# A change to a kernel

A Trainium2 kernel in raw Bass. Each change is traced through the code before it is run; then its result is given, and at the end why.

## The inputs

From the reference program:

~~~python
kernel_name = 'mk_cond_resid_d4_seqx_r4_b0f486'
~~~

The reference program's inputs, by name, type and shape:

~~~text
x: float32 [4, 512, 256]
cond_1024: float32 [4, 256]
L0_cond_w_q: float32 [256, 256]
L0_cond_b_q: float32 [256]
L0_cond_w_k: float32 [256, 256]
L0_cond_b_k: float32 [256]
L0_cond_w_v: float32 [256, 256]
L0_cond_b_v: float32 [256]
L0_cond_w_o: float32 [256, 256]
L0_cond_b_o: float32 [256]
L0_cond_w_f1: float32 [256, 1024]
L0_cond_b_f1: float32 [1024]
L0_cond_w_f2: float32 [1024, 256]
L0_cond_b_f2: float32 [256]
L0_cond_w_ada: float32 [256, 1536]
L0_cond_b_ada: float32 [1536]
L1_cond_W_z: float32 [256, 256]
L1_cond_U_z: float32 [256, 256]
L1_cond_C_z: float32 [256, 256]
L1_cond_b_z: float32 [256]
L1_cond_W_r: float32 [256, 256]
L1_cond_U_r: float32 [256, 256]
L1_cond_C_r: float32 [256, 256]
L1_cond_b_r: float32 [256]
L1_cond_W: float32 [256, 256]
L1_cond_U: float32 [256, 256]
L1_cond_C: float32 [256, 256]
L1_cond_b: float32 [256]
L2_cond_W_router: float32 [8, 512]
L2_cond_router_bias: float32 [8]
L2_cond_s_w1: float32 [2, 512, 256]
L2_cond_s_w3: float32 [2, 512, 256]
L2_cond_s_w2: float32 [2, 256, 512]
L2_cond_r_w1: float32 [8, 256, 256]
L2_cond_r_w2: float32 [8, 256, 256]
L3_cond_gate_w: float32 [768, 4]
L3_cond_gate_b: float32 [4]
L3_cond_time_w: float32 [256, 8]
L3_cond_time_b: float32 [8]
L3_cond_ew1: float32 [4, 256, 1024]
L3_cond_eb1: float32 [4, 1024]
L3_cond_ew2: float32 [4, 1024, 256]
L3_cond_eb2: float32 [4, 256]
L3_cond_sw1: float32 [256, 1024]
L3_cond_sb1: float32 [1024]
L3_cond_sw2: float32 [1024, 256]
L3_cond_sb2: float32 [256]
~~~

## The kernel

This version passes the check below. Parts that the changes do not touch are left out, as marked.

~~~python
import math
from contextlib import ExitStack
import concourse.bass as bass
from concourse import mybir
import numpy as np
ALU = mybir.AluOpType
# ... lines 7 to 12 stand in the diff
B, S, D = 4, 512, 256
NT = S // P
H = 16
HD = D // H
# ... lines 17 to 19 left out
MAX_TANH = float(np.float32(1.0 - 1e-5))
ATANH_MAX = float(np.arctanh(np.float64(np.float32(1.0 - 1e-5))))
# ... lines 22 to 25 left out
Q_SLOTS = ((0, 0, 1, 2), (0, 4, 1, 1), (1, 2, 1, 2), (1, 6, 1, 1), (2, 5, 2, 2))
K_SLOTS = ((0, 0, 2, 2), (0, 5, 1, 1), (1, 1, 2, 2), (1, 7, 1, 1), (2, 4, 2, 2))
L0_DVE_STEPS = 206
# ... lines 29 to 34 stand in the diff
            return ctx.enter_context(nc.sbuf_tensor(name, shape, dt))
        def sem(name):
            return ctx.enter_context(nc.semaphore(name))
        X = sb("x_tokens", [P, B * NT, D])
# ... lines 39 to 50 left out
        U = sb("u", [P, NT, D])
# ... lines 52 to 56 left out
        PT = sb("qk_parts", [P, 3, 2 * H, HD], BF16)
        ST = sb("qk_stack", [P, 2 * H, SLOTS, HD], BF16)
        QKT = sb("qk_t", [P, 2 * H, S], BF16)
# ... lines 60 to 63 left out
        PR = sb("probs", [P, 4, 2, S])
        OT = QKV[:].rearrange("p j h d -> p (j h d)")[:, 0:4 * S].rearrange("p (g t) -> p g t", g=4)
        OV = U[:].rearrange("p j (h d) -> p j h d", h=H)
        AT = sb("tangent", [P, NT, D])
        HB = PR[:].rearrange("p m c t -> p m (c t)")
        HTR = ST[:].rearrange("p h s d -> p (h s d)").bitcast(F32).rearrange("p (j f) -> p j f", j=2)
        BS = sb("bn", [P, NT, 6])
# ... lines 71 to 81 left out
        PS = ctx.enter_context(nc.psum_tensor("ps", [P, 8, 512], F32))
        loads, cond_in = sem("loads"), sem("cond_in")
        cond_ready, ada_mm, ada_done = sem("cond_ready"), sem("ada_mm"), sem("ada_done")
        dve_step, act_step = sem("dve_step"), sem("act_step")
        cols_ready, cols_done = sem("cols_ready"), sem("cols_done")
        u_ready, u_turned, u_copied, u_ss = sem("u_ready"), sem("u_turned"), sem("u_copied"), sem("u_ss")
        qkv_mm, qkv_out, qkv_sq, sq_summed = sem("qkv_mm"), sem("qkv_out"), sem("qkv_sq"), sem("sq_summed")
        stacked, stack_turned = sem("stacked"), sem("stack_turned")
        stack_copied_v, stack_copied_a = sem("stack_copied_v"), sem("stack_copied_a")
        scores_mm, probs_ready, pv_mm = sem("scores_mm"), sem("probs_ready"), sem("pv_mm")
        o_copied, o_turned, o_out, o_sq = sem("o_copied"), sem("o_turned"), sem("o_out"), sem("o_sq")
        attn_in, attn_turned, attn_copied = sem("attn_in"), sem("attn_turned"), sem("attn_copied")
        attn_mm, attn_out, attn_ss = sem("attn_mm"), sem("attn_out"), sem("attn_ss")
        h_mm, h_out, h_ss, h_turned, h_copied, ff_mm = (
            sem("h_mm"), sem("h_out"), sem("h_ss"), sem("h_turned"), sem("h_copied"), sem("ff_mm"))
        x_out, x_turned, x_copied = sem("x_out"), sem("x_turned"), sem("x_copied")
        def bank(n, a=0, z=512):
            return PS[:, n, a:z]
        def bank_bf(n):
            return PS[:, n, :].bitcast(BF16)
# ... lines 102 to 105 left out
        with nc.Block() as block:
            @block.sync
            def _(sp):
                sp.dma_start(cond[:], cond_t.rearrange("(k p) b -> p k b", p=P)).then_inc(cond_in, 16)
                sp.dma_start(W_ada, w_ada.rearrange("(k p) n -> p k n", p=P)).then_inc(cond_in, 16)
                sp.dma_start(X[:], x.rearrange("b (j p) d -> p (b j) d", p=P)).then_inc(loads, 16)
                for dst, src in ((Wqkv, w_qkv), (Wo, w_o), (F1, w_f1), (F2, w_f2)):
                    sp.dma_start(dst[:], src.rearrange("(k p) n -> p k n", p=P)).then_inc(loads, 16)
                for dst, src in ((bias_qkv, b_qkv), (bias_o, b_o), (bias_f1, b_f1), (bias_f2, b_f2), (bias_ada, b_ada)):
                    n = src.shape[0]
                    sp.dma_start(dst[:, 0:n], src.rearrange("(a n) -> a n", a=1).broadcast_to([P, n])).then_inc(loads, 16)
            @block.tensor
            def _(pe):
# ... lines 119 to 131 left out
                with pe.Fori(0, B) as i:
                    def turn(src, ready, ready_at, copied, copied_at, turned, b0):
                        for j in range(NT):
# ... lines 135 to 139 left out
                            mm.then_inc(turned, 1)
# ... lines 141 to 172 left out
                    def weighted(n):
# ... lines 174 to 177 left out
                        for q in range(4):
                            mm = pe.matmul(PS[32 * q:32 * q + 32, 6 + hg % 2, :], VP[:, kt, hg * 4 + q, :],
                                           PR[:, (2 * n + q // 2) % 4, q % 2, :], start=(kt == 0), stop=(kt == 3),
                                           skip_group_check=True)
# ... lines 182 to 227 left out
            def _(act):
                act.preload_act_table_set("natural_log_exp_and_others")
                with act.Fori(0, B) as i:
# ... lines 231 to 234 left out
                    def rsqrt(dst, src, tmp):
                        arrive()
                        act.activation(tmp, src, ACT.Ln).then_inc(act_step, 1)
                        step[0] += 1
                        act.wait_ge(act_step, i * ACT_STEPS + step[0])
                        act.activation(dst, tmp, ACT.Exp, scale=-0.5).then_inc(cols_done, 1)
                    def norm_and_turn(r, b0):
# ... lines 242 to 246 left out
                        for j in range(NT):
# ... lines 248 to 250 left out
                            act.activation(JKA[:], U[:, j, :], ACT.Square, accum_out=C[:, 7, j:j + 1]).then_inc(u_ss, 1)
# ... lines 252 to 313 left out
            def _(dve):
# ... lines 315 to 330 left out
                with dve.Fori(0, B) as i:
                    step, col, done = [0], [0], [0]
                    def link(ins):
                        step[0] += 1
                        ins.then_inc(dve_step, 1)
                        dve.wait_ge(dve_step, i * DVE_STEPS + step[0])
                    def ask(ins):
                        col[0] += 1
                        ins.then_inc(cols_ready, 1)
                        dve.wait_ge(cols_ready, i * COLS + col[0])
                    def answered():
                        done[0] += 1
                        dve.wait_ge(cols_done, i * COLS + done[0])
# ... lines 344 to 350 left out
                    def norm(r, src, scale, shift):
                        mean, var = MV[:, 0, :], MV[:, 1, :]
                        for j in range(NT):
                            ins = dve.bn_stats(BS[:, j, :], src(j))
# ... lines 355 to 433 left out
                    for j in range(NT):
# ... lines 435 to 445 left out
                        for half, copies in ((0, Q_SLOTS), (1, K_SLOTS)):
                            hs = slice(half * H, half * H + H)
                            for part, first, slot_step, n in copies:
                                dst = ST[:, hs, first:first + slot_step * (n - 1) + 1:slot_step, :]
                                src = PT[:, part, hs, :].unsqueeze(2).broadcast_to([P, H, n, HD])
                                dve.tensor_copy(dst, src).then_inc(stacked, 1)
# ... lines 452 to 487 left out
                    def mobius(r, src, gain, out):
                        dve.wait_ge(attn_ss, i * NT * 4 + r * NT * 2 + NT)
                        clamp(9, 10, 10)
                        for j in range(NT):
# ... lines 492 to 494 left out
                            link(dve.scalar_tensor_tensor(JKV[:], src(j), 1.0, AT[:, j, :], ALU.mult, ALU.mult,
# ... lines 496 to 515 left out
                        for j in range(NT):
                            link(dve.tensor_scalar(AT[:, j, :], AT[:, j, :], C[:, 5, j:j + 1], None, ALU.mult))
                            link(dve.scalar_tensor_tensor(out[:, j, :], src(j), C[:, 4, j:j + 1], AT[:, j, :],
# ... lines 519 to 521 left out
                    for j in range(NT):
                        dve.wait_ge(h_mm, i * NT + j + 1)
                        for n in range(2):
                            dve.scalar_tensor_tensor(HB[:, j, n * 512:n * 512 + 512], bank(2 * (j % 2) + n),
# ... lines 526 to 535 left out
                        dve.tensor_tensor(X2[:, j, :], X2[:, j, :], x_in(j), ALU.add).then_inc(x_out, 1)
                    for j in range(NT):
                        dve.wait_ge(x_turned, i * NT + j + 1)
# ... lines 539 to 551 stand in the diff
        Cv = sb("c_v_sb", [P, 2, 3 * D])
        cond = sb("cond_v", [P, 2, B])
        bias = sb("gru_bias", [B, 3 * D])
# ... lines 555 to 579 stand in the diff
            @block.sync
            def _(sp):
# ... lines 582 to 589 stand in the diff
                for n, (a, z) in enumerate(((0, 512), (512, 768))):
# ... lines 591 to 610 stand in the diff
                        for m in range(2):
# ... lines 612 to 631 stand in the diff
                with act.Fori(0, S // N) as i:
                    for s in range(N):
                        half, t = s // CH, s % CH
                        act.wait_ge(r_mm, i * N + s + 1)
                        act.activation(G[:, 1, :, :], gate(half, 1)[:, t, :, :], ACT.Sigmoid).then_inc(r_ready, 1)
# ... lines 637 to 675 stand in the diff
                        dve.wait_ge(ra_ready, at)
# ... lines 677 to 700 stand in the diff
    one = t[1]
    for n in range(2):
        link(dve.tensor_reduce(m, scores, AX.X, ALU.max))
# ... lines 704 to 706 left out
        link(dve.tensor_tensor(one, t[0], over(m), ALU.is_equal))
        if n == 0:
            link(dve.tensor_copy(picked, one))
# ... lines 710 to 729 stand in the diff
        bias = sb("router_bias_sb", [P, NE])
        rank = sb("rank", [P, NE])
        SIG = sb("router_scores", [P, T, NE])
# ... lines 733 to 735 left out
        T1 = sb("router_t1", [P, T, NE])
        M = sb("router_m", [P, 3, T])
        CL = sb("cond_logits", [P, NE])
# ... lines 739 to 748 stand in the diff
            sem("first_mm"), sem("gate_mm"), sem("activated"), sem("hidden_ready"), sem("second_mm"), sem("added"))
        units = [("s", e, m) for e in range(NS) for m in range(HS_T)] + [("r", e, m) for e in range(NE) for m in range(HR_T)]
        NU = len(units)
        with nc.Block() as block:
            @block.sync
            def _(sp):
# ... lines 755 to 764 stand in the diff
                pe.wait_ge(rows_ready, 1)
                for k in range(2):
                    pe.matmul(PS[:, 1, 0:NE], cond_rep[:, k, :], WR[:, 2 + k, :], start=(k == 0), stop=(k == 1))
                for t in range(T):
                    for k in range(2):
                        mm = pe.matmul(PS[:, 0, t * NE:t * NE + NE], XT[:, k, t * P:t * P + P], WR[:, k, :],
                                       start=(k == 0), stop=(k == 1), skip_group_check=True)
                mm.then_inc(logit_mm, 1)
                pe.wait_ge(gates_ready, 1)
                for t in range(T):
# ... lines 775 to 798 stand in the diff
                                      start=True, stop=True).then_inc(gate_mm, 1)
                        if u == 1:
                            pe.wait_ge(added, 2 * i + 1)
                        if u:
                            second(u - 1)
                    second(NU - 1)
            @block.scalar
            def _(act):
                act.wait_ge(logit_mm, 1)
                act.wait_ge(rows_ready, 2)
                act.activation(SIG[:], SEL[:], ACT.Sigmoid).then_inc(scored, 1)
                with act.Fori(0, XT_COLS // 512) as i:
# ... lines 811 to 817 stand in the diff
            def _(dve):
                count = [0]
                def link(ins):
                    count[0] += 1
                    ins.then_inc(step, 1)
# ... lines 823 to 825 left out
                link(dve.tensor_copy(pick[:], ident[0:NE, 0:NE].unsqueeze(2).broadcast_to([NE, NE, P])))
                dve.wait_ge(r_in, 48)
# ... lines 828 to 830 left out
                link(dve.tensor_copy(CL[:], PS[:, 1, 0:NE]))
                dve.tensor_tensor(SEL[:], PS[:, 0, 0:T * NE].rearrange("p (t e) -> p t e", e=NE),
# ... lines 833 to 844 left out
                link(dve.tensor_tensor(SIG[:], SIG[:], M[:, 2, :].unsqueeze(2).broadcast_to([P, T, NE]), ALU.mult))
                link(dve.tensor_tensor(BOTH[:], BOTH[:], M[:, 1, :].unsqueeze(2).broadcast_to([P, T, NE]), ALU.mult))
                dve.tensor_tensor(BOTH[:], BOTH[:], SIG[:], ALU.add).then_inc(gates_ready, 1)
# ... lines 848 to 865 stand in the diff
                        dve.scalar_tensor_tensor(xs, PS[:, OUT + f, :], 1.0 / (NS + TOP_K), xs,
                                                 ALU.mult, ALU.add).then_inc(added, 1)
                dve.wait_ge(added, 2 * (XT_COLS // 512) + 1)
def gated_experts(nc, gate_w, gate_b, time_w, time_b, ew1, ew2, sw1, sw2, b1, b2, cond_t, XT, ident, out):
    NE = ew1.shape[0]
    HT = FF // P
    L1_3 = S // 3
    with ExitStack() as ctx:
        def sb(name, shape, dt=F32):
            return ctx.enter_context(nc.sbuf_tensor(name, shape, dt))
        def sem(name):
            return ctx.enter_context(nc.semaphore(name))
# ... lines 878 to 887 left out
        SM = sb("range_sums", [P, 3, 2, B])
# ... lines 889 to 899 left out
        WB = sb("weights_all", [P, B, NE])
        F = sb("token_weights", [P, NE, XT_COLS])
        A1 = sb("activated3", [P, 2, 512])
        HB = sb("hidden3", [P, 3, 512])
        PS = ctx.enter_context(nc.psum_tensor("ps3", [P, 8, 512], F32))
        w_in, g_in, silu_done = sem("e_weights"), sem("g_in"), sem("silu_done")
        step, gate_in, gate_mm, ready, exped, diag, spread = (
            sem("g_step"), sem("gate_in_s"), sem("gate_mm3"), sem("logits_ready"), sem("exped"), sem("diag"), sem("spread"))
        first_mm, activated, h_ready, second_mm, summed, stored = (
            sem("first_mm3"), sem("activated_s"), sem("hidden_ready3"), sem("second_mm3"), sem("summed"), sem("stored"))
        units = [(e, m) for e in range(NE + 1) for m in range(HT)]
        NU = len(units)
        CHUNKS = XT_COLS // 512
        with nc.Block() as block:
            @block.sync
            def _(sp):
                sp.dma_start(GW[:], gate_w.rearrange("(k p) n -> p k n", p=P)).then_inc(g_in, 16)
                sp.dma_start(TW[:], time_w.rearrange("(k p) n -> p k n", p=P)).then_inc(g_in, 16)
                sp.dma_start(cond[:], cond_t.rearrange("(k p) b -> p k b", p=P)).then_inc(g_in, 16)
                sp.dma_start(GB[:], gate_b.rearrange("(a n) -> a n", a=1).broadcast_to([B, NE])).then_inc(g_in, 16)
                sp.dma_start(TB[:], time_b.rearrange("(a n) -> a n", a=1).broadcast_to([B, 2 * NE])).then_inc(g_in, 16)
                sp.dma_start(B1[:], b1).then_inc(w_in, 16)
                sp.dma_start(B2[:], b2).then_inc(w_in, 16)
                for e in range(NE + 1):
                    w1, w2 = (ew1[e], ew2[e]) if e < NE else (sw1, sw2)
                    sp.dma_start(W1[:, e, :, :], w1.rearrange("(k p) n -> p k n", p=P)).then_inc(w_in, 16)
                    sp.dma_start(W2[:, e, :, :], w2.rearrange("(k p) n -> p k n", p=P)).then_inc(w_in, 16)
                with sp.Fori(0, CHUNKS) as i:
                    sp.wait_ge(summed, (i + 1) * 2 + 1)
                    sp.dma_start(out.rearrange("(k p) n -> p k n", p=P)[:, :, bass.ds(i * 512, 512)],
                                 XT[:, :, bass.ds(i * 512, 512)]).then_inc(stored, 16)
                sp.wait_ge(stored, 16 * CHUNKS)
            WEIGHTS = 16 * 2 * (NE + 2)
            @block.tensor
            def _(pe):
# ... lines 935 to 941 left out
                mm.then_inc(gate_mm, 1)
# ... lines 943 to 945 left out
                pe.wait_ge(w_in, WEIGHTS)
                with pe.Fori(0, CHUNKS) as i:
                    def second(u):
                        e, m = units[u]
                        pe.wait_ge(h_ready, i * NU + u + 1)
# ... lines 951 to 954 left out
                    for u, (e, m) in enumerate(units):
                        if u >= 3:
                            pe.wait_ge(activated, i * NU + u - 2)
# ... lines 958 to 967 left out
            def _(act):
# ... lines 969 to 972 left out
                act.wait_ge(w_in, WEIGHTS)
                with act.Fori(0, CHUNKS) as i:
                    for u, (e, m) in enumerate(units):
                        act.wait_ge(first_mm, i * NU + u + 1)
                        if u >= 2:
                            act.wait_ge(h_ready, i * NU + u - 1)
# ... lines 979 to 981 left out
            def _(dve):
                count = [0]
                def link(ins):
                    count[0] += 1
                    ins.then_inc(step, 1)
# ... lines 987 to 992 left out
                for r in range(3):
                    ins = dve.tensor_reduce(SM[:, r, :, :], x4[:, :, :, bounds[r]:bounds[r + 1]], AX.X, ALU.add)
# ... lines 995 to 1002 left out
                dve.wait_ge(gate_mm, 1)
                dve.wait_ge(g_in, 80)
                link(dve.tensor_tensor(LG[:], PS[0:B, 1, 0:NE], GB[:], ALU.add))
                link(dve.tensor_tensor(MOD[:], PS[0:B, 0, 0:2 * NE], TB[:], ALU.add))
# ... lines 1007 to 1021 left out
                dve.tensor_tensor(BD[:], BOTH[:].unsqueeze(1).broadcast_to([B, B, NE]),
                                  ident[0:B, 0:B].unsqueeze(2).broadcast_to([B, B, NE]), ALU.mult).then_inc(diag, 1)
                dve.wait_ge(spread, 1)
                link(dve.tensor_copy(WB[:].rearrange("p b e -> p (b e)"), PS[:, 2, 0:B * NE]))
                for e in range(NE):
                    f = F[:, e, :].rearrange("p (t b) -> p t b", b=B)
                    ins = dve.tensor_copy(f, WB[:, :, e].unsqueeze(1).broadcast_to([P, S, B]))
                link(ins)
                dve.memset(F[:, 1, L1_3 * B:2 * L1_3 * B], 0.0)
                link(dve.memset(F[:, 2, 0:L1_3 * B], 0.0))
                dve.wait_ge(w_in, WEIGHTS)
# ... lines 1033 to 1035 left out
                with dve.Fori(0, CHUNKS) as i:
                    for u, (e, m) in enumerate(units):
                        dve.wait_ge(activated, i * NU + u + 1)
                        if u >= 3:
                            dve.wait_ge(second_mm, i * NU + u - 2)
                        if e < NE:
                            dve.tensor_tensor(HB[:, u % 3, :], A1[:, u % 2, :], F[:, e, bass.ds(i * 512, 512)],
                                              ALU.mult).then_inc(h_ready, 1)
                        else:
                            dve.tensor_copy(HB[:, u % 3, :], A1[:, u % 2, :]).then_inc(h_ready, 1)
                    dve.wait_ge(second_mm, (i + 1) * NU)
                    k = 0
                    for f in range(2):
                        xs = XT[:, f, bass.ds(i * 512, 512)]
                        dve.scalar_tensor_tensor(xs, PS[:, f, :], B2[:, NE, f:f + 1], xs, ALU.add, ALU.add).then_inc(step, 1)
                        k += 1
                        for e in range(NE):
                            dve.wait_ge(step, before + i * SUMS + k)
                            ins = dve.scalar_tensor_tensor(xs, F[:, e, bass.ds(i * 512, 512)], B2[:, e, f:f + 1], xs,
                                                           ALU.mult, ALU.add)
                            if e < NE - 1:
                                ins.then_inc(step, 1)
                                k += 1
                        ins.then_inc(summed, 1)
def layers(nc, x, cond_t, l0, l1, l2, l3, eye, out):
    with ExitStack() as ctx:
        XT = ctx.enter_context(nc.sbuf_tensor("xt", [P, 2, XT_COLS + CH * B], F32))
        ident = ctx.enter_context(nc.sbuf_tensor("ident", [P, P], F32))
        ident_bf = ctx.enter_context(nc.sbuf_tensor("ident_bf", [P, P], BF16))
        eye_in, ident_ready = ctx.enter_context(nc.semaphore("eye_in")), ctx.enter_context(nc.semaphore("ident_ready"))
        with nc.Block() as block:
            @block.sync
            def _(sp):
                sp.dma_start(ident[:], eye).then_inc(eye_in, 16)
            @block.vector
            def _(dve):
                dve.memset(XT[:, :, XT_COLS:], 0.0)
                dve.wait_ge(eye_in, 16)
# ... lines 1074 to 1081 stand in the diff
    from concourse.bass_utils import run_bass_kernel_spmd
    def own(name):
        return np.asarray(inputs[name])
    def joined(prefix, names):
# ... lines 1086 to 1091 stand in the diff
    a, g, m, e = "L0_cond_", "L1_cond_", "L2_cond_", "L3_cond_"
    groups = {
        "x": [own("x")], "cond_t": [turned("cond_1024")],
        "l0": [joined(a, ("w_q", "w_k", "w_v")), joined(a, ("b_q", "b_k", "b_v"))]
# ... lines 1096 to 1102 stand in the diff
    }
    nc = bacc.Bacc("TRN2", target_bir_lowering=False, num_devices=1)
    arrays, args = {}, {}
    for group, values in groups.items():
        args[group] = []
        for n, v in enumerate(values):
            name = f"in_{group}_{n}"
            arrays[name] = np.ascontiguousarray(v)
            args[group].append(nc.dram_tensor(name, arrays[name].shape, mybir.dt.from_np(arrays[name].dtype),
                                              kind="ExternalInput").ap())
    out = nc.dram_tensor("out_t", (D, XT_COLS), F32, kind="ExternalOutput").ap()
    layers(nc, args["x"][0], args["cond_t"][0], args["l0"], args["l1"], args["l2"], args["l3"], args["eye"][0], out)
    r = run_bass_kernel_spmd(nc, [arrays], core_ids=[0])
    return r.results[0]["out_t"].reshape(D, S, B).transpose(2, 1, 0)
~~~

## The check

Each version is built for the chip and then run in the instruction-level simulator with its race detector on. The run must end, and the outputs must be finite and agree with the reference within bounds. A version can fail by a data race, a semaphore race, a deadlock, NaN or inf, wrong values, a read of memory that it has not written, or a refusal by the build. The simulator fills memory that was never written with NaN and refuses most reads of bytes that still belong to an earlier tile.

## Change 1, to the kernel above

~~~diff
--- before.py
+++ after.py
@@ -7,6 +7,7 @@
 ACT = mybir.ActivationFunctionType
 AX = mybir.AxisListType
 F32 = mybir.dt.float32
+F32R = mybir.dt.float32r
 BF16 = mybir.dt.bfloat16
 F16 = mybir.dt.float16
 P = 128
@@ -29,6 +30,15 @@
 CH = 16
 XT_COLS = B * S
 TOP_K = 2
+N_SHARED, N_ROUTED = 2, 8
+HID_S, HID_R = 512, 256
+PRODUCTS = ((0, 0), (0, 1), (1, 0))
+L2_SHAPES = ((N_SHARED, 2, HID_S), (N_SHARED, 2, HID_S), (N_SHARED, HID_S // P, D), (N_ROUTED, 2, HID_R), (N_ROUTED, HID_R // P, D))
+L2_COLS = sum(e * k * n for e, k, n in L2_SHAPES)
+def parts_of(w, n):
+    at = sum(e * k * c for e, k, c in L2_SHAPES[:n])
+    e, k, c = L2_SHAPES[n]
+    return w[:, at:at + e * k * c].rearrange("p (e k c) -> p e k c", e=e, k=k)
 def hyperbolic_block(nc, x, cond_t, w_qkv, b_qkv, w_o, b_o, w_f1, b_f1, w_f2, b_f2, w_ada, b_ada, XT, ident, ident_bf):
     with ExitStack() as ctx:
         def sb(name, shape, dt=F32):
@@ -539,13 +549,17 @@
                         dve.tensor_copy(XT[:].rearrange("p k (t b) -> p k t b", b=B)[:, :, j * P:j * P + P, bass.ds(i, 1)],
                                         bank(j % 2, 0, D).rearrange("p (k t a) -> p k t a", k=2, a=1)).then_inc(x_copied, 1)
                     assert (step[0], col[0], done[0]) == (DVE_STEPS, COLS, COLS), (step, col, done)
-def gru(nc, w_x, u_h, c_v, b_v, cond_t, XT, ident_bf):
+def gru(nc, w_x, u_h, c_v, b_v, cond_t, XT, ident_bf, w_next, next_parts):
+    NEXT = L2_COLS // (S // (2 * CH))
     with ExitStack() as ctx:
         def sb(name, shape, dt=F32):
             return ctx.enter_context(nc.sbuf_tensor(name, shape, dt))
         def sem(name):
             return ctx.enter_context(nc.semaphore(name))
-        Wx = sb("w_x_sb", [P, 2, 3 * D])
+        Wf = sb("w_x_sb", [P, 2, 3 * D])
+        Wx = sb("w_x_parts", [P, 3, 2, 3 * D], BF16)
+        XP = sb("x_parts", [P, 3, 2, CH * B], BF16)
+        XR = sb("x_rest", [P, 2, CH * B])
         Uf = sb("u_h_sb", [P, 2, 3 * D])
         Ur = sb("u_rest", [P, 2, 3 * D])
         U = sb("u_parts", [P, 3, 2, 3 * D], BF16)
@@ -555,25 +569,30 @@
         V = sb("v_sum", [B, 3 * D])
         V1 = sb("v_parts", [B, 3, 3 * D], BF16)
         pick = sb("pick_batch", [B, CH, B], BF16)
-        HS = sb("states", [P, 2, 2 * CH + 1, B])
-        HP = sb("state_parts", [P, 2, 2, B], F16)
+        HS = sb("states", [P, 2 * CH + 1, 2 * B * 2])
+        HA = sb("state_a", [P, 2 * B * 2], F16)
+        HB = sb("state_b", [P, 2, B], F16)
+        ZS = sb("scan_factors", [P, 2 * B * 2])
+        NK = sb("scan_terms", [P, 2 * B * 2])
         RP = sb("reset_parts", [P, 2, 2, B], F16)
         RH = sb("reset_state", [P, 2, B])
-        G = sb("gates", [P, 3, 2, B])
-        KEEP = sb("kept", [P, 2, B])
-        NEW = sb("new", [P, 2, B])
+        G = sb("gates", [P, 2, 2, B])
+        ZH = sb("z_state", [P, 2, B])
+        WN = sb("next_weights", [P, 2, NEXT // 2])
         PS = ctx.enter_context(nc.psum_tensor("gate_sums", [P, 2, 3, 512], F32))
         w_in, c_in = sem("gru_weights"), sem("gru_c")
         prep, v_mm, v_ready = sem("gru_prep"), sem("v_mm"), sem("v_ready")
-        x_sum = sem("x_sum")
         r_mm, z_mm, n_mm = sem("r_mm"), sem("z_mm"), sem("n_mm")
         r_ready, z_ready, n_ready = sem("r_ready"), sem("z_ready"), sem("n_ready")
         ra_ready, rh_ready, rb_ready = sem("ra_ready"), sem("rh_ready"), sem("rb_ready")
-        zh_ready, keep_ready, new_ready = sem("zh_ready"), sem("keep_ready"), sem("new_ready")
+        zh_ready, zs_ready, keep_ready = sem("zh_ready"), sem("zs_ready"), sem("keep_ready")
         ha_ready, h_ready, hb_ready = sem("ha_ready"), sem("h_ready"), sem("hb_ready")
-        x_added = sem("x_added")
+        x_added, x_split = sem("x_added"), sem("x_split")
+        next_in, next_split = [sem("next_in_0"), sem("next_in_1")], sem("next_split")
         N = 2 * CH
         STATE = 2.0 ** 10
+        def pairs(ap, n):
+            return ap.rearrange("p (k b n) -> p k b n", b=B, n=2)[:, :, :, n]
         def gate(half, g):
             return PS[:, half, g, 0:CH * 2 * B].rearrange("p (t m b) -> p t m b", m=2, b=B)
         with nc.Block() as block:
@@ -582,8 +601,15 @@
                 sp.dma_start(Cv[:], c_v.rearrange("(k p) n -> p k n", p=P)).then_inc(c_in, 16)
                 sp.dma_start(cond[:], cond_t.rearrange("(k p) b -> p k b", p=P)).then_inc(c_in, 16)
                 sp.dma_start(bias[:], b_v.rearrange("(a n) -> a n", a=1).broadcast_to([B, 3 * D])).then_inc(c_in, 16)
-                sp.dma_start(Wx[:], w_x.rearrange("(k p) n -> p k n", p=P)).then_inc(w_in, 16)
+                sp.dma_start(Wf[:], w_x.rearrange("(k p) n -> p k n", p=P)).then_inc(w_in, 16)
                 sp.dma_start(Uf[:], u_h.rearrange("(k p) n -> p k n", p=P)).then_inc(w_in, 16)
+                for half in range(2):
+                    sp.dma_start(WN[:, half, :], w_next[:, half * NEXT // 2:(half + 1) * NEXT // 2]).then_inc(next_in[half], 16)
+                with sp.Fori(0, S // N - 1) as i:
+                    for half in range(2):
+                        sp.wait_ge(next_split, i * 8 + half * 4 + 4)
+                        sp.dma_start(WN[:, half, :], w_next[:, bass.ds(i * NEXT + NEXT + half * NEXT // 2, NEXT // 2)]
+                                     ).then_inc(next_in[half], 16)
             @block.tensor
             def _(pe):
                 pe.wait_ge(c_in, 48)
@@ -591,20 +617,25 @@
                     for k in range(2):
                         mm = pe.matmul(PS[0:B, 0, n, 0:z - a], cond[:, k, :], Cv[:, k, a:z], start=(k == 0), stop=(k == 1))
                 mm.then_inc(v_mm, 1)
-                pe.wait_ge(v_ready, 5)
+                pe.wait_ge(v_ready, 6)
                 pe.wait_ge(w_in, 32)
-                def project(half, at, pieces):
+                def project(half, pieces):
                     for g, m in pieces:
                         w = slice(g * D + m * P, g * D + m * P + P)
                         out = gate(half, g)[:, :, m, :]
                         for k in range(2):
-                            pe.matmul(out, Wx[:, k, w], XT[:, k, bass.ds(at, CH * B)].rearrange("p (t b) -> p t b", b=B),
-                                      start=(m == 0 and k == 0), stop=False, skip_group_check=True)
+                            for wp, xp in ((0, 0), (0, 1), (1, 0), (1, 1), (0, 2), (2, 0)):
+                                pe.matmul(out, Wx[:, wp, k, w], XP[:, xp, k, :].rearrange("p (t b) -> p t b", b=B),
+                                          start=(m == 0 and k == 0 and wp + xp == 0), stop=False, skip_group_check=True)
                         for part in range(3):
-                            mm = pe.matmul(out, V1[:, part, w], pick[:], start=False, stop=True, skip_group_check=True)
-                    return mm
+                            pe.matmul(out, V1[:, part, w], pick[:], start=False, stop=True, skip_group_check=True)
                 PIECES = [(g, m) for g in (1, 0, 2) for m in range(2)]
-                project(0, 0, PIECES).then_inc(x_sum, 1)
+                pe.wait_ge(x_split, 4)
+                project(0, PIECES)
+                def state_parts(part, k):
+                    return HB[:, k, :] if part else pairs(HA[:], 1)[:, k, :]
+                def reset_parts(part, k):
+                    return RP[:, part, k, :]
                 def state_share(out, g, parts, first, second):
                     for (ready, value), part, pieces in ((first, 0, 3), (second, 1, 2)):
                         pe.wait_ge(ready, value)
@@ -612,20 +643,21 @@
                             w = slice(g * D + m * P, g * D + m * P + P)
                             for k in range(2):
                                 for u in range(pieces):
-                                    mm = pe.matmul(out[:, m, :], U[:, u, k, w], parts[:, part, k, :],
+                                    mm = pe.matmul(out[:, m, :], U[:, u, k, w], parts(part, k),
                                                    start=False, stop=(part == 1), skip_group_check=True)
                     return mm
                 with pe.Fori(0, S // N) as i:
                     for s in range(N):
                         half, t = s // CH, s % CH
                         a, b = (ha_ready, i * N + s + 1), (hb_ready, i * N + s + 1)
-                        state_share(gate(half, 1)[:, t, :, :], 1, HP, a, b).then_inc(r_mm, 1)
-                        state_share(gate(half, 0)[:, t, :, :], 0, HP, a, b).then_inc(z_mm, 1)
-                        if t % 2 == 0 and t // 2 < 6:
-                            nxt = i * N * B + (half + 1) * CH * B
-                            project(1 - half, nxt, [PIECES[t // 2]])
-                        state_share(gate(half, 2)[:, t, :, :], 2, RP, (ra_ready, i * N + s + 1),
+                        state_share(gate(half, 1)[:, t, :, :], 1, state_parts, a, b).then_inc(r_mm, 1)
+                        state_share(gate(half, 0)[:, t, :, :], 0, state_parts, a, b).then_inc(z_mm, 1)
+                        state_share(gate(half, 2)[:, t, :, :], 2, reset_parts, (ra_ready, i * N + s + 1),
                                     (rb_ready, i * N + s + 1)).then_inc(n_mm, 1)
+                        if t == 4:
+                            pe.wait_ge(x_split, i * 8 + half * 4 + 8)
+                        if t >= 4 and t % 2 == 0:
+                            project(1 - half, [PIECES[t // 2 - 2]])
             @block.scalar
             def _(act):
                 act.preload_act_table_set("sigmoid_and_others")
@@ -637,39 +669,75 @@
                         act.wait_ge(z_mm, i * N + s + 1)
                         act.activation(G[:, 0, :, :], gate(half, 0)[:, t, :, :], ACT.Sigmoid).then_inc(z_ready, 1)
                         act.wait_ge(n_mm, i * N + s + 1)
-                        act.activation(G[:, 2, :, :], gate(half, 2)[:, t, :, :], ACT.Tanh).then_inc(n_ready, 1)
+                        act.activation(pairs(NK[:], 0), gate(half, 2)[:, t, :, :], ACT.Tanh).then_inc(n_ready, 1)
             @block.vector
             def _(dve):
-                dve.memset(HS[:, :, 0, :], 0.0).then_inc(h_ready, 1)
-                dve.memset(HP[:], 0.0).then_inc(ha_ready, 1)
+                dve.memset(HS[:, 0, :], 0.0).then_inc(h_ready, 1)
+                dve.memset(HA[:], 0.0).then_inc(ha_ready, 1)
+                dve.memset(ZS[:], 0.0).then_inc(prep, 1)
+                dve.memset(HB[:], 0.0).then_inc(hb_ready, 1)
                 dve.tensor_copy(pick[:], ident_bf[0:B, 0:B].unsqueeze(1).broadcast_to([B, CH, B])).then_inc(v_ready, 1)
                 dve.wait_ge(w_in, 32)
                 dve.tensor_scalar(Uf[:], Uf[:], 1.0 / STATE, None, ALU.mult).then_inc(prep, 1)
-                dve.wait_ge(prep, 1)
+                dve.wait_ge(prep, 2)
                 dve.tensor_copy(U[:, 0, :, :], Uf[:]).then_inc(prep, 1)
-                dve.wait_ge(prep, 2)
+                dve.wait_ge(prep, 3)
                 dve.tensor_tensor(Ur[:], Uf[:], U[:, 0, :, :], ALU.subtract).then_inc(prep, 1)
-                dve.wait_ge(prep, 3)
+                dve.wait_ge(prep, 4)
                 dve.tensor_copy(U[:, 1, :, :], Ur[:]).then_inc(prep, 1)
-                dve.wait_ge(prep, 4)
+                dve.wait_ge(prep, 5)
                 dve.tensor_tensor(U[:, 2, :, :], Ur[:], U[:, 1, :, :], ALU.subtract).then_inc(v_ready, 1)
                 dve.wait_ge(v_mm, 1)
                 dve.tensor_tensor(V[:, 0:512], PS[0:B, 0, 0, :], bias[:, 0:512], ALU.add).then_inc(prep, 1)
                 dve.tensor_tensor(V[:, 512:768], PS[0:B, 0, 1, 0:256], bias[:, 512:768], ALU.add).then_inc(prep, 1)
-                dve.wait_ge(prep, 6)
+                dve.wait_ge(prep, 7)
                 dve.tensor_copy(V1[:, 0, :], V[:]).then_inc(v_ready, 1)
                 dve.wait_ge(v_ready, 3)
                 dve.tensor_tensor(V[:], V[:], V1[:, 0, :], ALU.subtract).then_inc(prep, 1)
-                dve.wait_ge(prep, 7)
+                dve.wait_ge(prep, 8)
                 dve.tensor_copy(V1[:, 1, :], V[:]).then_inc(v_ready, 1)
                 dve.wait_ge(v_ready, 4)
                 dve.tensor_tensor(V1[:, 2, :], V[:], V1[:, 1, :], ALU.subtract).then_inc(v_ready, 1)
-                dve.memset(KEEP[:], 0.0).then_inc(hb_ready, 1)
+                dve.tensor_copy(Wx[:, 0, :, :], Wf[:]).then_inc(prep, 1)
+                dve.wait_ge(prep, 9)
+                dve.tensor_tensor(Wf[:], Wf[:], Wx[:, 0, :, :], ALU.subtract).then_inc(prep, 1)
+                dve.wait_ge(prep, 10)
+                dve.tensor_copy(Wx[:, 1, :, :], Wf[:]).then_inc(prep, 1)
+                dve.wait_ge(prep, 11)
+                dve.tensor_tensor(Wx[:, 2, :, :], Wf[:], Wx[:, 1, :, :], ALU.subtract).then_inc(v_ready, 1)
+                def split_x(n, at, done):
+                    xs = XT[:, :, bass.ds(at, CH * B)]
+                    if n:
+                        dve.wait_ge(x_split, done + n)
+                    if n == 0:
+                        ins = dve.tensor_copy(XP[:, 0, :, :], xs)
+                    elif n == 1:
+                        ins = dve.tensor_tensor(XR[:], xs, XP[:, 0, :, :], ALU.subtract)
+                    elif n == 2:
+                        ins = dve.tensor_copy(XP[:, 1, :, :], XR[:])
+                    else:
+                        ins = dve.tensor_tensor(XP[:, 2, :, :], XR[:], XP[:, 1, :, :], ALU.subtract)
+                    ins.then_inc(x_split, 1)
+                for n in range(4):
+                    split_x(n, 0, 0)
+                def split_next(n):
+                    half, piece, low = n // 4, n // 2 % 2, n % 2
+                    a = piece * NEXT // 4
+                    src = WN[:, half, a:a + NEXT // 4]
+                    high, rest = (w[:, bass.ds(i * NEXT + half * NEXT // 2 + a, NEXT // 4)] for w in next_parts)
+                    if low:
+                        dve.wait_ge(next_split, i * 8 + n)
+                        dve.tensor_tensor(rest, src, high.bitcast(F32), ALU.subtract).then_inc(next_split, 1)
+                    else:
+                        if piece == 0:
+                            dve.wait_ge(next_in[half], i * 16 + 16)
+                        dve.tensor_copy(high, src).then_inc(next_split, 1)
                 with dve.Fori(0, S // N) as i:
                     for s in range(N):
                         at = i * N + s + 1
-                        old, new = HS[:, :, s, :], HS[:, :, s + 1, :]
-                        dve.wait_ge(h_ready, at)
+                        old, new = pairs(HS[:, s, :], 1), HS[:, s + 1, :]
+                        if s == 0:
+                            dve.wait_ge(h_ready, at)
                         dve.wait_ge(r_ready, at)
                         dve.tensor_tensor(RP[:, 0, :, :], G[:, 1, :, :], old, ALU.mult).then_inc(ra_ready, 1)
                         dve.tensor_tensor(RH[:], G[:, 1, :, :], old, ALU.mult).then_inc(rh_ready, 1)
@@ -677,24 +745,31 @@
                         dve.wait_ge(rh_ready, at)
                         dve.tensor_tensor(RP[:, 1, :, :], RH[:], RP[:, 0, :, :], ALU.subtract).then_inc(rb_ready, 1)
                         dve.wait_ge(z_ready, at)
-                        dve.tensor_tensor(KEEP[:], G[:, 0, :, :], old, ALU.mult).then_inc(zh_ready, 1)
+                        dve.tensor_tensor(ZH[:], G[:, 0, :, :], old, ALU.mult).then_inc(zh_ready, 1)
+                        dve.tensor_scalar(pairs(ZS[:], 1), G[:, 0, :, :], STATE, None, ALU.mult).then_inc(zs_ready, 1)
                         dve.wait_ge(zh_ready, at)
-                        dve.tensor_tensor(KEEP[:], old, KEEP[:], ALU.subtract).then_inc(keep_ready, 1)
+                        dve.tensor_tensor(pairs(NK[:], 1), old, ZH[:], ALU.subtract).then_inc(keep_ready, 1)
+                        dve.wait_ge(keep_ready, at)
+                        dve.wait_ge(zs_ready, at)
                         dve.wait_ge(n_ready, at)
-                        dve.scalar_tensor_tensor(NEW[:], G[:, 2, :, :], STATE, G[:, 0, :, :], ALU.mult,
-                                                 ALU.mult).then_inc(new_ready, 1)
-                        dve.wait_ge(keep_ready, at)
-                        dve.wait_ge(new_ready, at)
-                        dve.tensor_tensor(HP[:, 0, :, :], KEEP[:], NEW[:], ALU.add).then_inc(ha_ready, 1)
-                        dve.tensor_tensor(new, KEEP[:], NEW[:], ALU.add).then_inc(h_ready, 1)
+                        dve.tensor_tensor_scan(HA[:], ZS[:], NK[:], 0.0, ALU.mult, ALU.add).then_inc(ha_ready, 1)
+                        dve.tensor_tensor_scan(new, ZS[:], NK[:], 0.0, ALU.mult, ALU.add).then_inc(h_ready, 1)
                         dve.wait_ge(ha_ready, at + 1)
                         dve.wait_ge(h_ready, at + 1)
-                        dve.tensor_tensor(HP[:, 1, :, :], new, HP[:, 0, :, :], ALU.subtract).then_inc(hb_ready, 1)
-                    dve.tensor_copy(HS[:, :, 0, :], HS[:, :, N, :])
+                        dve.tensor_tensor(HB[:], pairs(new, 1), pairs(HA[:], 1), ALU.subtract).then_inc(hb_ready, 1)
+                        if s % CH < 4:
+                            split_x(s % CH, (i * N + (s // CH + 1) * CH) * B, i * 8 + s // CH * 4 + 4)
+                        elif s % CH % 2 == 0 and s % CH < 12:
+                            split_next(s // CH * 4 + (s % CH - 4) // 2)
+                    dve.tensor_copy(HS[:, 0, :], HS[:, N, :]).then_inc(x_added, 1)
                     xs = XT[:, :, bass.ds(i * N * B, N * B)]
-                    dve.scalar_tensor_tensor(xs, HS[:, :, 1:N + 1, :].rearrange("p k t b -> p k (t b)"), 1.0 / STATE, xs,
-                                             ALU.mult, ALU.add).then_inc(x_added, 1)
-                    dve.wait_ge(x_added, i + 1)
+                    for k in range(2):
+                        states = HS[:, 1:N + 1, :].rearrange("p t (k b n) -> p k t b n", b=B, n=2)[:, k, :, :, 1]
+                        dve.scalar_tensor_tensor(xs[:, k, :].rearrange("p (t b) -> p t b", b=B), states, 1.0 / STATE,
+                                                 xs[:, k, :].rearrange("p (t b) -> p t b", b=B),
+                                                 ALU.mult, ALU.add).then_inc(x_added, 1)
+                    dve.wait_ge(x_added, i * 3 + 3)
+                dve.wait_ge(next_split, S // N * 8)
 def top_two(dve, link, scores, picked, t, m, rank, shape):
     def over(v):
         return v.unsqueeze(len(shape) - 1).broadcast_to(shape)
@@ -710,20 +785,16 @@
             link(dve.scalar_tensor_tensor(scores, one, -1e30, scores, ALU.mult, ALU.add))
         else:
             link(dve.tensor_tensor(picked, picked, one, ALU.add))
-def shared_and_routed(nc, w_router, router_bias, s_w1, s_w3, s_w2, r_w1, r_w2, cond_t, XT, ident):
-    NS, NE = s_w1.shape[0], r_w1.shape[0]
-    HS_T, HR_T = s_w1.shape[2] // P, r_w1.shape[2] // P
+def shared_and_routed(nc, w_router, router_bias, W, cond_t, XT, ident):
+    NS, NE, HS_T, HR_T = N_SHARED, N_ROUTED, HID_S // P, HID_R // P
+    SW1, SW3, SW2, RW1, RW2 = ([parts_of(w, n) for w in W] for n in range(5))
     T = XT_COLS // P
     with ExitStack() as ctx:
         def sb(name, shape, dt=F32):
             return ctx.enter_context(nc.sbuf_tensor(name, shape, dt))
         def sem(name):
             return ctx.enter_context(nc.semaphore(name))
-        SW1 = sb("s_w1_sb", [P, NS, 2, HS_T * P])
-        SW3 = sb("s_w3_sb", [P, NS, 2, HS_T * P])
-        SW2 = sb("s_w2_sb", [P, NS, HS_T, D])
-        RW1 = sb("r_w1_sb", [P, NE, 2, HR_T * P])
-        RW2 = sb("r_w2_sb", [P, NE, HR_T, D])
+        XP = [sb(f"x_part_{n}", [P, 2, XT_COLS], F32R) for n in range(2)]
         WR = sb("w_router_sb", [P, 4, NE])
         cond = sb("cond_r", [P, 2, B])
         cond_rep = sb("cond_cols", [P, 2, P])
@@ -739,10 +810,11 @@
         GT = sb("gates_t", [NE, XT_COLS])
         pick = sb("pick_expert", [NE, NE, P])
         A1 = sb("activated", [P, 2, 512])
-        HB = sb("hidden_2", [P, 3, 512])
+        HB = sb("hidden_2", [P, 2, 512])
+        HP = [sb(f"hidden_part_{n}", [P, 3, 512], F32R) for n in range(2)]
         PS = ctx.enter_context(nc.psum_tensor("ps2", [P, 8, 512], F32))
         OUT, PAIR, GATE = 0, 2, 6
-        w_in, r_in = sem("moe_weights"), sem("router_in")
+        r_in, x_split, h_full, h_high = sem("router_in"), sem("x_split_2"), sem("h_full"), sem("h_high")
         step, rows_ready, logit_mm, scored = sem("router_step"), sem("rows_ready"), sem("logit_mm"), sem("scored")
         gates_ready, gates_turned, gates_copied = sem("gates_ready"), sem("gates_turned"), sem("gates_copied")
         first_mm, gate_mm, activated, h_ready, second_mm, added = (
@@ -755,10 +827,6 @@
                 sp.dma_start(WR[:], w_router.rearrange("(k p) n -> p k n", p=P)).then_inc(r_in, 16)
                 sp.dma_start(cond[:], cond_t.rearrange("(k p) b -> p k b", p=P)).then_inc(r_in, 16)
                 sp.dma_start(bias[:], router_bias.rearrange("(a n) -> a n", a=1).broadcast_to([P, NE])).then_inc(r_in, 16)
-                for dst, src in ((SW1, s_w1), (SW3, s_w3), (SW2, s_w2), (RW1, r_w1), (RW2, r_w2)):
-                    for e in range(src.shape[0]):
-                        sp.dma_start(dst[:, e, :, :], src[e].rearrange("(k p) n -> p k n", p=P)).then_inc(w_in, 16)
-            WEIGHTS = 16 * (3 * NS + 2 * NE)
             @block.tensor
             def _(pe):
                 pe.wait_ge(r_in, 48)
@@ -775,24 +843,27 @@
                     mm = pe.transpose(PS[0:NE, 2 + t // 4, t % 4 * P:t % 4 * P + P], BOTH[:, t, :], ident[:])
                 mm.then_inc(gates_turned, 1)
                 pe.wait_ge(gates_copied, 1)
-                pe.wait_ge(w_in, WEIGHTS)
+                pe.wait_ge(x_split, 2)
                 with pe.Fori(0, XT_COLS // 512) as i:
                     def second(u):
                         kind, e, m = units[u]
                         w = SW2 if kind == "s" else RW2
                         pe.wait_ge(h_ready, i * NU + u + 1)
                         for f in range(2):
-                            mm = pe.matmul(PS[:, OUT + f, :], w[:, e, m, f * P:f * P + P], HB[:, u % 3, :],
-                                           start=(u == 0), stop=(u == NU - 1), skip_group_check=True)
+                            for wp, hp in PRODUCTS:
+                                mm = pe.matmul(PS[:, OUT + f, :], w[wp][:, e, m, f * P:f * P + P], HP[hp][:, u % 3, :],
+                                               start=(u == 0 and wp + hp == 0), stop=(u == NU - 1), skip_group_check=True)
                         mm.then_inc(second_mm, 1)
                     for u, (kind, e, m) in enumerate(units):
                         if u >= 2:
-                            pe.wait_ge(h_ready, i * NU + u - 1)
+                            pe.wait_ge(h_full, i * NU + u - 1)
                         pair = PAIR + 2 * (u % 2)
                         for n, w in enumerate((SW1, SW3) if kind == "s" else (RW1,)):
                             for k in range(2):
-                                mm = pe.matmul(PS[:, pair + n, :], w[:, e, k, m * P:m * P + P],
-                                               XT[:, k, bass.ds(i * 512, 512)], start=(k == 0), stop=(k == 1))
+                                for wp, xp in PRODUCTS:
+                                    mm = pe.matmul(PS[:, pair + n, :], w[wp][:, e, k, m * P:m * P + P],
+                                                   XP[xp][:, k, bass.ds(i * 512, 512)], start=(k == 0 and wp + xp == 0),
+                                                   stop=(k == 1), skip_group_check=True)
                         mm.then_inc(first_mm, 1)
                         if kind == "r" and m == 0:
                             pe.matmul(PS[:, GATE + e % 2, :], pick[:, e, :], GT[:, bass.ds(i * 512, 512)],
@@ -811,7 +882,7 @@
                     for u, (kind, e, m) in enumerate(units):
                         act.wait_ge(first_mm, i * NU + u + 1)
                         if u >= 2:
-                            act.wait_ge(h_ready, i * NU + u - 1)
+                            act.wait_ge(h_full, i * NU + u - 1)
                         act.activation(A1[:, u % 2, :], PS[:, PAIR + 2 * (u % 2), :],
                                        ACT.Silu if kind == "s" else ACT.Gelu).then_inc(activated, 1)
             @block.vector
@@ -848,18 +919,26 @@
                 dve.sem_inc(added, 1)
                 dve.wait_ge(gates_turned, 1)
                 dve.tensor_copy(GT[:], PS[0:NE, 2:6, :].rearrange("p a b -> p (a b)")).then_inc(gates_copied, 1)
+                dve.tensor_copy(XP[0][:], XT[:, :, 0:XT_COLS]).then_inc(x_split, 1)
+                dve.wait_ge(x_split, 1)
+                dve.tensor_tensor(XP[1][:], XT[:, :, 0:XT_COLS], XP[0][:].bitcast(F32), ALU.subtract).then_inc(x_split, 1)
                 with dve.Fori(0, XT_COLS // 512) as i:
                     for u, (kind, e, m) in enumerate(units):
                         dve.wait_ge(activated, i * NU + u + 1)
+                        if kind == "s":
+                            dve.scalar_tensor_tensor(HB[:, u % 2, :], PS[:, PAIR + 2 * (u % 2) + 1, :], 1.0 / NS,
+                                                     A1[:, u % 2, :], ALU.mult, ALU.mult).then_inc(h_full, 1)
+                        else:
+                            dve.wait_ge(gate_mm, i * NE + e + 1)
+                            dve.tensor_tensor(HB[:, u % 2, :], PS[:, GATE + e % 2, :], A1[:, u % 2, :],
+                                              ALU.mult).then_inc(h_full, 1)
                         if u >= 3:
                             dve.wait_ge(second_mm, i * NU + u - 2)
-                        if kind == "s":
-                            dve.scalar_tensor_tensor(HB[:, u % 3, :], PS[:, PAIR + 2 * (u % 2) + 1, :], 1.0 / NS,
-                                                     A1[:, u % 2, :], ALU.mult, ALU.mult).then_inc(h_ready, 1)
-                        else:
-                            dve.wait_ge(gate_mm, i * NE + e + 1)
-                            dve.tensor_tensor(HB[:, u % 3, :], PS[:, GATE + e % 2, :], A1[:, u % 2, :],
-                                              ALU.mult).then_inc(h_ready, 1)
+                        dve.wait_ge(h_full, i * NU + u + 1)
+                        dve.tensor_copy(HP[0][:, u % 3, :], HB[:, u % 2, :]).then_inc(h_high, 1)
+                        dve.wait_ge(h_high, i * NU + u + 1)
+                        dve.tensor_tensor(HP[1][:, u % 3, :], HB[:, u % 2, :], HP[0][:, u % 3, :].bitcast(F32),
+                                          ALU.subtract).then_inc(h_ready, 1)
                     dve.wait_ge(second_mm, (i + 1) * NU)
                     for f in range(2):
                         xs = XT[:, f, bass.ds(i * 512, 512)]
@@ -1074,8 +1153,11 @@
                 dve.tensor_copy(ident_bf[:], ident[:]).then_inc(ident_ready, 1)
                 dve.wait_ge(ident_ready, 1)
         hyperbolic_block(nc, x, cond_t, *l0, XT, ident, ident_bf)
-        gru(nc, *l1, cond_t, XT, ident_bf)
-        shared_and_routed(nc, *l2, cond_t, XT, ident)
+        w_router, router_bias, w_experts = l2
+        with ExitStack() as held:
+            parts = [held.enter_context(nc.sbuf_tensor(f"l2_weights_{n}", [P, L2_COLS], F32R)) for n in ("high", "low")]
+            gru(nc, *l1, cond_t, XT, ident_bf, w_experts, parts)
+            shared_and_routed(nc, w_router, router_bias, parts, cond_t, XT, ident)
         gated_experts(nc, *l3, cond_t, XT, ident, out)
 def kernel(**inputs):
     from concourse import bacc
@@ -1086,6 +1168,8 @@
         return np.concatenate([own(prefix + n) for n in names], axis=-1)
     def turned(name):
         return own(name).swapaxes(-1, -2)
+    def row_tiles(w):
+        return w.reshape(len(w), -1, P, w.shape[-1]).transpose(2, 0, 1, 3).reshape(P, -1)
     def features_first(prefix, routed, shared):
         both = np.concatenate([own(prefix + routed), own(prefix + shared)[None]])
         return both.reshape(len(both), -1, P).transpose(2, 0, 1)
@@ -1096,7 +1180,8 @@
               + [own(a + n) for n in ("w_o", "b_o", "w_f1", "b_f1", "w_f2", "b_f2", "w_ada", "b_ada")],
         "l1": [joined(g, ("W_z", "W_r", "W")), joined(g, ("U_z", "U_r", "U")), joined(g, ("C_z", "C_r", "C")),
                joined(g, ("b_z", "b_r", "b"))],
-        "l2": [turned(m + "W_router"), own(m + "router_bias")] + [turned(m + n) for n in ("s_w1", "s_w3", "s_w2", "r_w1", "r_w2")],
+        "l2": [turned(m + "W_router"), own(m + "router_bias"),
+               np.concatenate([row_tiles(turned(m + n)) for n in ("s_w1", "s_w3", "s_w2", "r_w1", "r_w2")], axis=1)],
         "l3": [own(e + n) for n in ("gate_w", "gate_b", "time_w", "time_b", "ew1", "ew2", "sw1", "sw2")]
               + [features_first(e, "eb1", "sb1"), features_first(e, "eb2", "sb2")],
         "eye": [np.eye(P, dtype=np.float32)],
~~~

### Trace

1. The diff in order.
 - Constants: `F32R`, `PRODUCTS`, `L2_SHAPES`, `L2_COLS`, `parts_of`.
 - `gru`: `Wx` becomes three bf16 parts of `Wf`, and `XP`/`XR` split x. `HS`, `HA`, `ZS` and `NK` are pair layouts for a scan. `WN` stages layer 2's weights. New semaphores are `zs_ready`, `x_split`, `next_in`, `next_split`.
 - The sync queue gains a loop of DMAs. `project` moves to t = 4..14. The state update becomes `tensor_tensor_scan`.
 - `shared_and_routed`: weights arrive as `parts`; `XP`, `HP`, `h_full` and `h_high` are new; `w_in` is gone.
 - `layers` and `kernel`: `parts` are held over both blocks, and the experts are packed on the host.

2. Shapes. `L2_COLS` = 2048+2048+2048+4096+4096 = 14336. `NEXT` = 14336 // 16 = 896, with no remainder. A half is 448 columns, a piece 224. `row_tiles` yields p, e, k, n order, which is the order `parts_of` undoes. `l2` has three values and three are unpacked.

3. Is there space? Held: 114688 for the parts, 16896 for `XT`, 768 for the identities, so 132352 bytes. The second block adds 32768 (`XP`), 12288 (`HP`), 8192 (`GT`), 4096 each for `pick`, `A1`, `HB`, 1024 for `cond_rep` and about 3 KiB of small tiles: near 202000. The Trainium skill puts the usable partition at about 208 KiB, 212992 bytes. `gru` adds roughly 61 KiB to the same base, which is less.

4. Preparation counts. `prep`: ZS 1, Uf 2, U0 3, Ur 4, U1 5, the V sums 6 and 7, V residue 8, Wx0 9, Wf residue 10, Wx1 11. Every wait names the count of its producer. `v_ready`: pick 1, U2 2, V1 parts 3, 4, 5, Wx2 6; the tensor queue waits for 6. `hb_ready` loses the KEEP memset but gains `dve.memset(HB[:], 0.0).then_inc(hb_ready, 1)`, so it still starts at 1.

5. x parts. The four calls before the loop bring `x_split` to 4, and `pe.wait_ge(x_split, 4)` precedes `project(0, PIECES)`. At i=0, s=0..3 it reaches 8, and t=4 of half 0 asks 8. At s=16..19 it reaches 12, and half 1 asks 12. At i=15 half 1 reaches 132 and asks 120+4+8 = 132. Could the write at s=16 hit `XP` while the product at t=14 reads it? That write follows the wait on `n_ready` for s=16, hence `n_mm` for s=16, which the tensor queue issues after the t=14 products; its matmuls complete in order, as the Trainium skill's TensorE page states. The last split reads columns 2048..2111, the zeroed tail of `XT`.

6. PSUM in `project`. `start` falls only on m=0, k=0, pair (0,0), clearing the bank; m=1 then finds clear bits and overwrites. The target is half 1-half. Its last ACT reader is t=15 of the half before, and `n_ready`, then `hb_ready`, stand between. `PIECES[t // 2 - 2]` gives 0..5 for t=4..14, all six before the next half.

7. The scan. `ZS` even entries stay 0 from the memset, odd ones are z·1024. `NK` even holds n, odd holds old − z·old. The even state is 0·state + n; the odd state is z·1024·n + keep, which is the former `KEEP + NEW`. All 16 entries of `NK` are written each step before the scans: `keep_ready` and `zs_ready` at `at`, `n_ready` at `at`. The first trip waits 1 on each.

8. Does ACT's Tanh write `NK` even while DVE writes `NK` odd? Yes, nothing orders those two, but the elements are disjoint 4-byte words under stride 2, so no byte is shared. Can the next Tanh overtake the scans? It needs `n_mm` of the next step, which needs `ra_ready` of that step, after DVE has waited for `ha_ready` and `h_ready` at `at + 1`. That closes it. `HA` is overwritten only after `n_ready`, behind the r and z products that read it; `HB` likewise.

9. The `h_ready` wait now stands only at s=0. For later s, the previous step already waited `at + 1`. At the wrap, the copy to `HS[:, 0, :]` and the two x additions make three `x_added` counts, and `i * 3 + 3` is waited. The `states` view takes odd entries, strides 16 over t and 2 over b, matching `xs` per k.

10. Staged weights. Split calls fall at s=4,6,8,10 and 20,22,24,26, n=0..7. Odd n waits `i * 8 + n`, so its high part has landed. `next_in[half]` is 16 after the first load; the refill waits `next_split` at i·8+4 or +8, after all four splits of that half. At i=15 the wait is 256, made of 1+15 loads. One DMA per semaphore is in flight, as the Trainium skill's DMA page asks. No circular wait appears: the refill needs only earlier splits. The last count, 128, is waited, and the block ends before the experts read.

11. Experts. Does `HB` at two slots get overwritten early? At unit u−1, DVE waits `h_high` for its own copy, which sits behind the subtraction of u−2 on a queue the Trainium skill calls strict FIFO; the subtraction's reading is finished. `HP` slot u%3 waits `second_mm` at u−2, so second(u−3) is done. For a new chunk, `second_mm` at (i+1)·24 covers u<3. `A1` and the pair banks wait `h_full` at u−1, which proves both readers of unit u−2 done. The gate bank e%2 is rewritten at u=8+2e, after unit u−2, while its last reader was u−3.

12. Operand legality. Both sides of the expert products are F32R, written by copies or subtractions in that dtype; the high parts are read back through a same-width bitcast. N is 512, one bank. `x_split` 2 guards `XP`; the copy is made before `added` changes `XT`, so each chunk uses the old x. The scans take SBUF operands only, with quadrant 0 starts.

13. Weighing. No count disagrees and no first read lacks a writer. The riskiest access is the interleaved `NK`, closed by disjoint elements for the writes and by `dve.wait_ge(n_ready, at)` for the scan. Remaining doubt lies with how the builder treats float32r operands and the scan. The forecast is a pass.

Verdict before the run: it passes the check (chance of passing: 83 in 100).

### Result

The version passed the check.

## Why change 1 passed

A near version failed with a semaphore race:

~~~text
SemaphoreRace: DVE (I-8372) waits for semaphore $167 next_in >= 16, which can be met by SP (I-2683) (incremented it to 16) and also by SP (I-2684) (incremented it to 32): on hardware the wait may pass after either.
~~~

From that version to this one:

~~~diff
--- before.py
+++ after.py
@@ -589,5 +589,5 @@
         ha_ready, h_ready, hb_ready = sem("ha_ready"), sem("h_ready"), sem("hb_ready")
         x_added, x_split = sem("x_added"), sem("x_split")
-        next_in, next_split = sem("next_in"), sem("next_split")
+        next_in, next_split = [sem("next_in_0"), sem("next_in_1")], sem("next_split")
         N = 2 * CH
         STATE = 2.0 ** 10
@@ -605,10 +605,10 @@
                 sp.dma_start(Uf[:], u_h.rearrange("(k p) n -> p k n", p=P)).then_inc(w_in, 16)
                 for half in range(2):
-                    sp.dma_start(WN[:, half, :], w_next[:, half * NEXT // 2:(half + 1) * NEXT // 2]).then_inc(next_in, 16)
+                    sp.dma_start(WN[:, half, :], w_next[:, half * NEXT // 2:(half + 1) * NEXT // 2]).then_inc(next_in[half], 16)
                 with sp.Fori(0, S // N - 1) as i:
                     for half in range(2):
                         sp.wait_ge(next_split, i * 8 + half * 4 + 4)
                         sp.dma_start(WN[:, half, :], w_next[:, bass.ds(i * NEXT + NEXT + half * NEXT // 2, NEXT // 2)]
-                                     ).then_inc(next_in, 16)
+                                     ).then_inc(next_in[half], 16)
             @block.tensor
             def _(pe):
@@ -731,5 +731,5 @@
                     else:
                         if piece == 0:
-                            dve.wait_ge(next_in, i * 32 + half * 16 + 16)
+                            dve.wait_ge(next_in[half], i * 16 + 16)
                         dve.tensor_copy(high, src).then_inc(next_split, 1)
                 with dve.Fori(0, S // N) as i:
~~~

The place most easily broken is the staging buffer `WN`. Before the loop the sync queue issues two loads, one per half, with no wait between them. The near version gave both the one semaphore `next_in`, and DVE waited `i * 32 + half * 16 + 16`, which is 16 for the first half. The message names that pair: the wait for 16 "can be met by SP (I-2683)" and "also by SP (I-2684)". Issue order on the sync queue does not order completion, so DVE could split half 0 before its bytes had all landed.

The rule comes from the message and from the Trainium skill's DMA page: two DMAs in flight that share a semaphore can fill each other's count, so where a wait counts only one of them, each in-flight slot needs its own.

Here `next_in` is a list, each load increments `next_in[half]`, and DVE waits `next_in[half]` at `i * 16 + 16`. A refill of a half follows `sp.wait_ge(next_split, i * 8 + half * 4 + 4)`. That count is reached only after DVE has passed its wait on the earlier load of that half. So at most one load per semaphore is in flight; the last wait, at i=15, is 256, from 16 loads. The pass is the simulator's; a chip was not run.

The trace in hindsight. The forecast was right. Step 10 decided it: it set the wait of `next_in[half]` against its loads, tied the refill to `next_split`, and noted that one DMA per semaphore is in flight. Step 13 named the interleaved `NK` as the riskiest access, while the near version failed at `next_in`, which step 10 had already closed. Step 3's "about 3 KiB of small tiles" rested partly on left-out lines; the pass settles that the space suffices. It also settles the doubt in step 13 about float32r operands and the scan, as far as the build and the simulator go.

To carry over. When a double-buffered DMA prefetch is added, check that no two loads that can be in flight together increment the same semaphore where a wait counts only one of them, and that each refill waits for a count reached only after the consumer has waited for that slot's previous load.
